# A change to a kernel

A Trainium2 kernel in raw Bass. Each change is traced through the code before it is run; then its result is given, and at the end why.

## The inputs

The reference program's inputs, by name, type and shape:

~~~text
L0_attn_x: float32 [4, 1024, 128]
L0_attn_Wq: float32 [2, 128, 128]
L0_attn_Wk: float32 [128, 128]
L0_attn_Wv: float32 [128, 128]
L0_attn_Wo: float32 [128, 256]
L0_ffn_wg1: float32 [128, 32]
L0_ffn_bg1: float32 [32]
L0_ffn_wg2: float32 [32, 40]
L0_ffn_bg2: float32 [40]
L0_ffn_We: float32 [20, 128, 128]
L0_ffn_be: float32 [20, 128]
L1_attn_W_in: float32 [384, 128]
L1_attn_W_out: float32 [128, 128]
L1_attn_ln_g: float32 [128]
L1_attn_ln_b: float32 [128]
L1_ffn_w1: float32 [4, 128, 512]
L1_ffn_b1: float32 [4, 512]
L1_ffn_w2: float32 [4, 512, 128]
L1_ffn_b2: float32 [4, 128]
L1_ffn_wr: float32 [128, 4]
L1_ffn_br: float32 [4]
L2_attn_q_w: float32 [128, 128]
L2_attn_q_b: float32 [128]
L2_attn_k_w: float32 [128, 128]
L2_attn_k_b: float32 [128]
L2_attn_v_w: float32 [128, 128]
L2_attn_v_b: float32 [128]
L2_attn_out_w: float32 [128, 128]
L2_attn_out_b: float32 [128]
L2_attn_rel_emb: float32 [32, 16]
L2_attn_grep_w: float32 [8, 8]
L2_attn_grep_b: float32 [8]
L2_attn_grep_a: float32 [16]
L2_ffn_w_q: float32 [2048, 128]
L2_ffn_keys: float32 [8, 32, 2, 128]
L2_ffn_expert_down: float32 [1024, 128]
L2_ffn_expert_up: float32 [1024, 128]
L2_ffn_norm_w: float32 [128]
L3_attn_A: float32 [64, 64]
L3_attn_Bm: float32 [128, 64]
L3_attn_W_imp: float32 [128, 64]
L3_attn_W_router: float32 [64, 128]
L3_attn_compress: float32 [64, 128, 128]
L3_attn_K: float32 [4096, 128]
L3_attn_V: float32 [4096, 128]
L3_ffn_gate_w: float32 [8, 128]
L3_ffn_expert_bias: float32 [8]
L3_ffn_w_up: float32 [8, 176, 128]
L3_ffn_w_down: float32 [8, 128, 176]
L3_ffn_shared_w_up: float32 [176, 128]
L3_ffn_shared_w_down: float32 [128, 176]
~~~

## The kernel

This version passes the check below. Parts that the changes do not touch are left out, as marked.

~~~python
from contextlib import ExitStack
import concourse.bass as bass
from concourse import mybir
import numpy as np
F32 = mybir.dt.float32
BF16 = mybir.dt.bfloat16
U32 = mybir.dt.uint32
ALU = mybir.AluOpType
ACT = mybir.ActivationFunctionType
AX = mybir.AxisListType
P = 128
B = 4
T = 1024
TILES = T // P
HALF = 512
HALVES = T // HALF
# ... lines 17 to 35 stand in the diff
        self.claimed += 1
        self.free.wait(pe, it, max(0, n + 1 - len(self.banks)))
        return self.banks[n % len(self.banks)]
    def filled(self, matmul):
        self.full.by(matmul)
    def take(self, eng, it):
        n = self.taken
        self.taken += 1
        self.full.wait(eng, it, n + 1)
        return self.banks[n % len(self.banks)]
    def emptied(self, instruction):
        self.free.by(instruction)
    def settle(self, eng, it):
        self.free.wait(eng, it, self.taken)
    def close(self):
        assert self.claimed == self.taken == self.per, (self.claimed, self.taken, self.per)
class Steps:
    def __init__(self, eng, sem):
        self.eng, self.sem, self.n = eng, sem, 0
# ... lines 55 to 57 left out
    def settle(self):
        if self.n:
            self.eng.wait_ge(self.sem, self.n)
# ... lines 61 to 63 left out
    def restart(self):
        self.settle()
        if self.n:
            self.eng.sem_clear(self.sem)
        self.n = 0
def bare(eng, passed):
    eng.sem_inc(passed, 1)
class Room:
    def __init__(self, ctx, nc, stage):
        self.ctx, self.nc, self.stage, self.sems = ctx, nc, stage, []
# ... lines 74 to 80 stand in the diff
        return self.ctx.enter_context(self.nc.psum_tensor(f"{self.stage}_{name}", shape, dtype))
    def sem(self, name):
# ... lines 83 to 92 stand in the diff
        last = pe.transpose(bank[:, i * P:(i + 1) * P], tile, ident)
    ring.filled(last)
# ... lines 95 to 115 left out
def split_in_three(steps, eng, whole, parts, rest):
    steps.link(eng.tensor_copy(parts(0), whole))
    steps.link(eng.tensor_tensor(rest, whole, parts(0), ALU.subtract))
    steps.link(eng.tensor_copy(parts(1), rest))
    return eng.tensor_tensor(parts(2), rest, parts(1), ALU.subtract)
def causal_attention_stage(nc, x_in, x_out, c):
    HEADS = 2
    UNITS = TILES
    PAIRS = [(u + 2) // 2 for u in range(UNITS)]
    with ExitStack() as ctx:
        m = Room(ctx, nc, "att")
# ... lines 127 to 142 left out
        neg_max = m.sb("neg_max", [P, 2, HEADS]); row_sum = m.sb("row_sum", [P, UNITS, HEADS])
# ... lines 144 to 150 left out
        to_act = [m.psum(f"to_act{i}", [P, HALF]) for i in range(2)]
# ... lines 152 to 164 stand in the diff
        def rotation_bank(n): return 2 * (n + 1)
        def output_bank(u): return HALVES * 6 + 2 * u + 1
        moments_ready = m.event("moments_ready", UNITS)
        rstd_ready = m.event("rstd_ready", UNITS)
        y_ready = m.event("y_ready", 1)
        dve_steps, pool_steps = m.sem("dve_steps"), m.sem("pool_steps")
# ... lines 171 to 177 stand in the diff
                sp.dma_start(dst[:], src).then_inc(consts.sem, 16)
            def next_batch(b, following):
                if following is not None:
                    A.free.wait(sp, b, xT_bank(HALVES - 1))
                    bare(sp, passed)
                    x_proj_in.by(sp.dma_start(x_proj[:], x_in[following]))
                y_ready.wait(sp, b, 1)
                bare(sp, passed)
                if following is not None:
                    x_res_in.by(sp.dma_start(x_res[:], x_in[following]))
                stored.by(sp.dma_start(x_out[b], y[:]))
            x_proj_in.by(sp.dma_start(x_proj[:], x_in[0]))
            x_res_in.by(sp.dma_start(x_res[:], x_in[0]))
# ... lines 191 to 197 stand in the diff
            pool.memset(power[:], -0.5).then_inc(built, 1)
# ... lines 199 to 203 left out
            with pool.Fori(0, B) as b:
                n = 0
                for g in range(HALVES):
                    cols = slice(g * HALF, (g + 1) * HALF)
                    for out in (qT[:, 0, cols], qT[:, 1, cols], kT[:, cols]):
                        V.free.wait(pool, b, rotation_bank(n))
                        rotated.by(pool.tensor_tensor(out, turned[:, n % 2, 0, :], turned[:, n % 2, 1, :], ALU.add))
                        n += 1
                for u in range(UNITS):
# ... lines 213 to 218 left out
        def _(act):
            with act.Fori(0, B) as b:
# ... lines 221 to 229 left out
                def exps(u):
                    s, keys = u % 2, (u + 1) * P
                    for h in range(HEADS):
                        maxed.wait(act, b, u * HEADS + h + 1)
                        exped.by(act.activation(probs[:, s, h, 0:keys], scores[:, h, 0:keys], ACT.Exp,
# ... lines 235 to 237 left out
                for u in range(UNITS):
                    if u + 1 < UNITS:
# ... lines 240 to 250 left out
        def _(dve):
            steps = Steps(dve, dve_steps)
            dve.wait_ge(consts.sem, 16 * len(loads))
            with dve.Fori(0, B) as b:
                n = 0
                for g in range(HALVES):
                    cols = slice(g * HALF, (g + 1) * HALF)
                    for cos, sin in ((cos_q, sin_q), (cos_q, sin_q), (cos_k, sin_k)):
                        rotated.wait(dve, b, max(0, n - 1))
# ... lines 260 to 274 left out
                def residual(u):
                    s = u % 2
                    exped.wait(dve, b, (u + 1) * HEADS)
# ... lines 278 to 292 left out
                for u in range(UNITS):
                    if u + 1 < UNITS:
                        maxes(u + 1)
                    if u == 1:
                        stored.wait(dve, b, 0)
# ... lines 298 to 308 left out
        def _(pe):
            pe.wait_ge(consts.sem, 16 * len(loads))
            pe.wait_ge(built, 4)
            with pe.Fori(0, B) as b:
# ... lines 313 to 328 left out
                def score(u):
                    rotated.wait(pe, b, 3 * (u // PER_HALF + 1))
                    for h in range(HEADS):
                        exped.wait(pe, b, max(0, (u - 1) * HEADS + h + 1))
# ... lines 333 to 341 left out
                def transpose_probs(u):
                    for j in range(PAIRS[u]):
                        bank = A.claim(pe, b)
                        if j == 0:
                            exped.wait(pe, b, (u + 1) * HEADS)
# ... lines 347 to 368 left out
                for u in range(UNITS):
                    if u + 1 < UNITS:
# ... lines 371 to 375 left out
                project(UNITS - 1)
        A.close(); V.close()
def gelu_gated_experts_stage(nc, x_in, x_out, c):
    E, H = 20, 32
    LAG = 3
    with ExitStack() as ctx:
        m = Room(ctx, nc, "moe0")
# ... lines 383 to 401 left out
        to_act = [m.psum(f"to_act{i}", [P, HALF]) for i in range(2)]
# ... lines 403 to 409 stand in the diff
        def hT_bank(g): return HALVES + g + 1
# ... lines 411 to 415 left out
        shifted_ready = m.event("shifted_ready", 1)
# ... lines 417 to 430 stand in the diff
                sp.dma_start(dst[:], src).then_inc(consts.sem, 16)
            def next_batch(b, following):
                y_ready.wait(sp, b, 1)
                bare(sp, passed)
                if following is not None:
                    x_loaded.by(sp.dma_start(x[:], x_in[following]))
                stored.by(sp.dma_start(x_out[b], y[:]))
            x_loaded.by(sp.dma_start(x[:], x_in[0]))
# ... lines 439 to 445 stand in the diff
            pool.memset(power[:], -0.5).then_inc(built, 1)
# ... lines 447 to 459 left out
        def _(act):
            with act.Fori(0, B) as b:
# ... lines 462 to 474 left out
                for g in range(HALVES):
                    summed.wait(act, b, g + 1)
                    if g:
                        V.full.wait(act, b, output_bank(g - 1))
                    yT_ready.by(act.activation(yT[:], sums[:, g, :], ACT.Copy))
        @block.vector
        def _(dve):
# ... lines 482 to 484 left out
            with dve.Fori(0, B) as b:
# ... lines 486 to 495 left out
                steps.link(dve.tensor_reduce(total[:], exps[:], AX.X, ALU.add))
# ... lines 497 to 500 left out
                def finish(g):
# ... lines 502 to 508 left out
                    if g == 0:
                        stored.wait(dve, b, 0)
# ... lines 511 to 521 left out
        def _(pe):
            pe.wait_ge(consts.sem, 16 * len(loads))
            pe.wait_ge(built, 6)
            with pe.Fori(0, B) as b:
                x_loaded.wait(pe, b, 1)
# ... lines 527 to 549 left out
                def put_back(g):
                    bank = V.claim(pe, b)
                    yT_ready.wait(pe, b, g + 1)
# ... lines 553 to 555 left out
                for g in range(HALVES):
                    A.free.wait(pe, b, gT_f_bank(g))
                    yT_ready.wait(pe, b, 0)
# ... lines 559 to 573 left out
def linear_attention_stage(nc, x_in, x_out, c):
# ... lines 575 to 577 left out
    with ExitStack() as ctx:
        m = Room(ctx, nc, "lin")
# ... lines 580 to 593 left out
        y = m.sb("y", [P, TILES, P])
# ... lines 595 to 601 stand in the diff
        def kqv_bank(t): return HALVES + t + 1
# ... lines 603 to 610 left out
        y_ready = m.event("y_ready", 1)
# ... lines 612 to 618 stand in the diff
                sp.dma_start(dst[:], src).then_inc(consts.sem, 16)
            def next_batch(b, following):
                y_ready.wait(sp, b, 1)
                bare(sp, passed)
                if following is not None:
                    x_loaded.by(sp.dma_start(x[:], x_in[following]))
                stored.by(sp.dma_start(x_out[b], y[:]))
            x_loaded.by(sp.dma_start(x[:], x_in[0]))
# ... lines 627 to 633 stand in the diff
            pool.memset(power[:], -0.5).then_inc(built, 1)
# ... lines 635 to 670 left out
        def _(dve):
            steps = Steps(dve, dve_steps)
            dve.wait_ge(consts.sem, 16 * len(loads))
            with dve.Fori(0, B) as b:
                x_loaded.wait(dve, b, 1)
# ... lines 676 to 695 left out
                for g in range(HALVES):
# ... lines 697 to 708 left out
                    if g == 0:
                        stored.wait(dve, b, 0)
# ... lines 711 to 748 left out
def gelu_experts_stage(nc, x_in, x_out, c):
    E, H = 4, 512
    CHUNKS = E * H // P
    PER_EXPERT = H // P
    LAG = 2
    with ExitStack() as ctx:
        m = Room(ctx, nc, "moe1")
        w1 = m.sb("w1", [P, CHUNKS, P]); b1 = m.sb("b1", [P, CHUNKS]); w2 = m.sb("w2", [P, CHUNKS, P])
# ... lines 757 to 759 left out
        gelu_b1 = m.sb("gelu_b1", [P, CHUNKS, E])
# ... lines 761 to 772 left out
        to_act = [m.psum(f"to_act{i}", [P, HALF]) for i in range(2)]
        to_dve = [m.psum("to_dve", [P, HALF])]
        outs = [m.psum(f"outs{i}", [P, HALF]) for i in range(PER_HALF)]
# ... lines 776 to 782 stand in the diff
        def xT_bank(g): return g + 1
# ... lines 784 to 791 left out
        y_ready = m.event("y_ready", 1)
# ... lines 793 to 799 stand in the diff
                sp.dma_start(dst[:], src).then_inc(consts.sem, 16)
            def next_batch(b, following):
                y_ready.wait(sp, b, 1)
                bare(sp, passed)
                if following is not None:
                    x_loaded.by(sp.dma_start(x[:], x_in[following]))
                stored.by(sp.dma_start(x_out[b], y[:]))
            x_loaded.by(sp.dma_start(x[:], x_in[0]))
# ... lines 808 to 814 stand in the diff
            pool.memset(power[:], -0.5).then_inc(built, 1)
# ... lines 816 to 824 left out
        def _(act):
# ... lines 826 to 830 left out
            with act.Fori(0, B) as b:
# ... lines 832 to 836 left out
                for n in range(HALVES * CHUNKS):
                    bank = A.take(act, b)
                    ch = n % CHUNKS
# ... lines 840 to 845 left out
        def _(dve):
# ... lines 847 to 851 left out
            dve.sem_inc(ready, 1)
            dve.wait_ge(consts.sem, 16 * len(loads))
            dve.wait_ge(idle_full, 1)
            steps.link(dve.tensor_tensor(idle[:], to_dve[0][0:E, 0:P], b2[:], ALU.add))
            steps.link(dve.tensor_tensor(offset[:], b2[:], idle[:], ALU.subtract))
            dve.sem_inc(idle_ready, 1)
# ... lines 858 to 861 left out
            dve.sem_inc(built, 1)
            with dve.Fori(0, B) as b:
# ... lines 864 to 881 left out
                for g in range(HALVES):
# ... lines 883 to 887 left out
                    banks = [O.take(dve, b) for _ in range(PER_HALF)]
# ... lines 889 to 901 left out
                    if g == 0:
                        stored.wait(dve, b, 0)
# ... lines 904 to 909 left out
        def _(pe):
# ... lines 911 to 919 left out
            with pe.Fori(0, B) as b:
                x_loaded.wait(pe, b, 1)
# ... lines 922 to 928 left out
                banks = []
                for n in range(HALVES * CHUNKS + LAG):
# ... lines 931 to 942 left out
                    if n >= LAG:
                        g, ch = divmod(n - LAG, CHUNKS)
                        e, k = divmod(ch, PER_EXPERT)
                        if ch == 0:
                            banks = [O.claim(pe, b) for _ in range(PER_HALF)]
                        A.free.wait(pe, b, hT_bank(n - LAG))
                        for i in range(PER_HALF):
                            ins = pe.matmul(banks[i][:, e * P:(e + 1) * P],
                                            hT[:, (n - LAG) % (LAG + 1), i * P:(i + 1) * P], w2[:, ch, :],
                                            start=k == 0, stop=k == PER_EXPERT - 1)
                            if ch == CHUNKS - 1:
                                O.filled(ins)
                        if ch == CHUNKS - 1:
# ... lines 956 to 964 left out
def across_batches_attention_stage(nc, x_in, x_out, c):
    HEADS, D = 16, 8
    U = 2
    S = B
# ... lines 969 to 971 left out
    with ExitStack() as ctx:
        m = Room(ctx, nc, "rel")
# ... lines 974 to 990 left out
        to_act = [m.psum(f"to_act{i}", [P, HALF]) for i in range(3)]
# ... lines 992 to 998 stand in the diff
        def cT_bank(u): return U + u + 1
# ... lines 1000 to 1011 left out
        loads = [(w[:, 0:3 * P], c["w"]), (qw[:], c["qw"]), (bias[:, 0:3 * P], c["bias"]), (qb[:], c["qb"]),
                 (rep[:], c["rep"]), (head_mask[:], c["head_mask"]), (grep_b[:], c["grep_b"]),
                 (grep_a[:], c["grep_a"]), (pbias[:], c["pbias"]), (out_b[:], c["out_b"]), (wo[:], c["wo"]),
# ... lines 1015 to 1021 stand in the diff
                sp.dma_start(dst, src).then_inc(consts.sem, 16)
            def load(i):
                for u in range(U):
                    sp.dma_start(x[:, u], tiles_in[i * U + u]).then_inc(x_loaded.sem, 16)
            def next_tiles(i, following):
# ... lines 1027 to 1030 left out
                for u in range(U):
                    sp.dma_start(tiles_out[i * U + u], y[:, u]).then_inc(stored.sem, 16)
            load(0)
# ... lines 1034 to 1040 stand in the diff
                spread(probs[:, u * S + i, :, :], 3, D),
                qkv[:, u, :, V0:V0 + P].rearrange("p j (h d) -> p j h d", d=D), ALU.mult)
        @block.gpsimd
        def _(pool):
# ... lines 1045 to 1048 left out
            with pool.Fori(0, TILES // U) as it:
                for u in range(U):
                    x_loaded.wait(pool, it, 1)
# ... lines 1052 to 1076 left out
        def _(dve):
            steps = Steps(dve, dve_steps)
            dve.wait_ge(consts.sem, 16 * len(loads))
            steps.link(dve.tensor_reduce(rep2[:], rep[:].rearrange("p (a e) -> p a e", a=2), AX.X, ALU.add))
# ... lines 1081 to 1084 left out
            steps.do(dve.tensor_reduce(grep_b2[:], grep_b[:].rearrange("p (a e) -> p a e", a=2), AX.X, ALU.add))
            dve.wait_ge(gates_full, 1)
            steps.do(dve.tensor_scalar(w[:, G0:COLS], to_dve[0][:, 0:2 * HEADS], SCALE, None, ALU.mult))
            steps.link(dve.tensor_scalar(bias[:, G0:COLS], to_dve[1][:, 0:2 * HEADS], SCALE, None, ALU.mult))
# ... lines 1089 to 1091 left out
            dve.sem_inc(built, 1)
            with dve.Fori(0, TILES // U) as it:
# ... lines 1094 to 1144 left out
                stored.wait(dve, it, 0)
# ... lines 1146 to 1153 left out
        def _(pe):
# ... lines 1155 to 1157 left out
            pe.matmul(to_dve[0][:, 0:2 * HEADS], qw[:], flat, start=True, stop=True)
            pe.matmul(to_dve[1][:, 0:2 * HEADS], qb[:], flat, start=True, stop=True).then_inc(gates_full, 1)
            pe.wait_ge(built, 3)
            with pe.Fori(0, TILES // U) as it:
                x_loaded.wait(pe, it, 1)
# ... lines 1163 to 1180 left out
def product_keys_stage(nc, x_in, x_out, c):
    HEADS, KEYS, TOP, E = 8, 32, 8, 1024
    CHUNKS = E // P
# ... lines 1184 to 1186 left out
    UNITS = TILES * HEADS
    ON_POOL = (1, 4, 6)
    SLOTS = 3
    with ExitStack() as ctx:
        m = Room(ctx, nc, "pk")
        wq = m.sb("wq", [P, 2 * HEADS, P]); keys = m.sb("keys", [P, 2 * HEADS, KEYS])
        w_sim = m.sb("w_sim", [P, SIMS])
        down = m.sb("down", [P, E]); up = m.sb("up", [P, CHUNKS, P]); gain = m.sb("gain", [P, 1])
# ... lines 1195 to 1200 left out
        gelu = m.sb("gelu", [P, HALVES, CHUNKS, HALF])
# ... lines 1202 to 1206 left out
        weighed = m.sb("weighed", [P, 2, CHUNKS, P])
# ... lines 1208 to 1210 left out
        to_act = [m.psum(f"to_act{i}", [P, HALF]) for i in range(2)]
        weights = [m.psum(f"weights{i}", [P, CHUNKS * P]) for i in range(2)]
# ... lines 1213 to 1219 stand in the diff
        def xnT_bank(g): return g + 1
# ... lines 1221 to 1228 left out
        over_ready = m.event("over_ready", UNITS)
        level_ready = m.event("level_ready", UNITS)
# ... lines 1231 to 1237 left out
        on_dve = [n for n in range(UNITS) if n % HEADS not in ON_POOL]
        on_pool = [n for n in range(UNITS) if n % HEADS in ON_POOL]
# ... lines 1240 to 1243 left out
        def wait_shifted(eng, b, n):
            if n % HEADS in ON_POOL:
                shifted_pool_ready.wait(eng, b, on_pool.index(n) + 1)
            else:
                shifted_ready.wait(eng, b, on_dve.index(n) + 1)
        def wait_summed(eng, b, n):
            t, h = divmod(n, HEADS)
            if h == HEADS - 1:
                C.full.wait(eng, b, t + 1)
            else:
                summed.wait(eng, b, t * (HEADS - 1) + h + 1)
        def shift(eng, n):
# ... lines 1256 to 1262 stand in the diff
                sp.dma_start(dst[:], src).then_inc(consts.sem, 16)
            def next_batch(b, following):
                y_ready.wait(sp, b, 1)
                bare(sp, passed)
                if following is not None:
                    x_loaded.by(sp.dma_start(x[:], x_in[following]))
                stored.by(sp.dma_start(x_out[b], y[:]))
            x_loaded.by(sp.dma_start(x[:], x_in[0]))
# ... lines 1271 to 1277 stand in the diff
            pool.memset(power[:], -0.5).then_inc(built, 1)
# ... lines 1279 to 1301 left out
        def _(act):
            act.wait_ge(consts.sem, 16 * len(loads))
            steps = Steps(act, act_steps)
            with act.Fori(0, B) as b:
                x_loaded.wait(act, b, 1)
# ... lines 1307 to 1316 left out
                def gelus(count, first):
                    for n in range(first, first + count):
                        g, ch = divmod(n, CHUNKS)
                        bank = A.take(act, b)
                        A.emptied(act.activation(gelu[:, g, ch, :], bank[:], ACT.Gelu))
                gelus(CHUNKS, 0)
                for n in range(UNITS):
                    t, h = divmod(n, HEADS)
                    if h == 0 and t < PER_HALF:
                        gelus(CHUNKS // PER_HALF, CHUNKS + t * CHUNKS // PER_HALF)
# ... lines 1327 to 1331 left out
        def _(dve):
            steps = Steps(dve, dve_steps)
            dve.wait_ge(sim_full, 1)
            dve.tensor_copy(w_sim[:], to_dve[0][:]).then_inc(sim_ready, 1)
            with dve.Fori(0, B) as b:
                x_loaded.wait(dve, b, 1)
# ... lines 1338 to 1370 left out
                def weigh(t):
                    bank = C.take(dve, b)
                    g, at = divmod(t, PER_HALF)
                    if at == 0:
                        A.free.wait(dve, b, gelu_bank((g + 1) * CHUNKS - 1))
# ... lines 1376 to 1383 left out
                def normalise(g):
                    tiles = slice(g * PER_HALF, (g + 1) * PER_HALF)
                    rstd_ready.wait(dve, b, g + 1)
                    if g == 0:
                        stored.wait(dve, b, 0)
# ... lines 1389 to 1415 left out
        def _(pe):
# ... lines 1417 to 1421 left out
            with pe.Fori(0, B) as b:
# ... lines 1423 to 1436 left out
                def project_up(t):
# ... lines 1438 to 1441 left out
                    for ch in range(CHUNKS):
                        ins = pe.matmul(state["bank"][:, i * P:(i + 1) * P], weighed[:, t % 2, ch, :], up[:, ch, :],
                                        start=ch == 0, stop=ch == CHUNKS - 1)
                    if i == PER_HALF - 1:
                        V.filled(ins)
                project_down(CHUNKS, 0)
                for t in range(TILES):
                    if t < PER_HALF:
                        project_down(CHUNKS // PER_HALF, CHUNKS + t * CHUNKS // PER_HALF)
                    bank = C.claim(pe, b)
                    for h in range(HEADS):
# ... lines 1453 to 1455 left out
                        for part in (over, level):
                            for ch in range(CHUNKS):
# ... lines 1458 to 1469 left out
def top_keys_stage(nc, x_in, x_out, c):
    STATE, NEURONS, KEYS, TOP = 64, 64, 4096, 8
    CHUNKS = KEYS // HALF
    LEVELS = T.bit_length() - 1
    COLS = NEURONS + B
    PAIR = 2
    SQRT_WIDTH = float(P) ** 0.5
    with ExitStack() as ctx:
        m = Room(ctx, nc, "tk")
# ... lines 1479 to 1484 left out
        x = m.sb("x", [P, PAIR, TILES, P]); xT = m.sb("xT", [P, B, T]); xT_now = m.sb("xT_now", [P, T])
# ... lines 1486 to 1499 left out
        y = m.sb("y", [P, TILES, P])
# ... lines 1501 to 1510 stand in the diff
        now_ready = m.event("now_ready", 1)
        chain_full, chain_ready, exp_ready = m.sem("chain_full"), m.sem("chain_ready"), m.sem("exp_ready")
# ... lines 1513 to 1527 stand in the diff
        dve_steps, pool_steps, act_steps = m.sem("dve_steps"), m.sem("pool_steps"), m.sem("act_steps")
# ... lines 1529 to 1535 left out
        def pieces(l):
            cols = T >> (l + 1)
            per = max(1, HALF // cols)
            return [(b0, min(per, B)) for b0 in range(0, B, min(per, B))]
        def source(l):
            return u if l == 0 else folded[(l - 1) % 2]
        def piece(l, b0, n):
            cols = T >> (l + 1)
            src = source(l)[:, b0:b0 + n, 0:2 * cols].rearrange("s b (c two) -> s b c two", two=2)
# ... lines 1545 to 1551 stand in the diff
                x_loaded[s].by(sp.dma_start(x[:, s], x_in[s]))
            for dst, src in loads:
# ... lines 1554 to 1564 stand in the diff
                if following is not None:
                    r_ready.wait(sp, b, HALVES)
                    bare(sp, passed)
                    x_again.by(sp.dma_start(x[:, 0], x_in[following]))
                y_ready.wait(sp, b, 1)
                bare(sp, passed)
                stored.by(sp.dma_start(x_out[b], y[:]))
# ... lines 1572 to 1578 stand in the diff
            pool.memset(power[:], -0.5).then_inc(built, 1)
# ... lines 1580 to 1583 left out
            with pool.Fori(0, B) as b:
                def mix(t):
                    slot = t % 2
                    scaled.wait(pool, b, t + 1)
                    steps.link(pool.tensor_tensor(halved[:], values[:, slot, 0:4, :], values[:, slot, 4:8, :], ALU.add))
                    steps.link(pool.tensor_tensor(halved[:, 0:2, :], halved[:, 0:2, :], halved[:, 2:4, :], ALU.add))
                    if t == 0:
                        r_ready.wait(pool, b, 0)
# ... lines 1592 to 1596 left out
                for t in range(TILES):
                    slot = t % 2
                    index_ready.wait(pool, b, t + 1)
# ... lines 1600 to 1612 left out
        def _(act):
            act.wait_ge(consts.sem, 16 * len(loads))
            with act.Fori(0, B // PAIR) as bb:
                for s in range(PAIR):
                    for g in range(HALVES):
                        bank = X.take(act, bb)
                        X.emptied(act.activation(xT[:, bb * PAIR + s, g * HALF:(g + 1) * HALF], bank[:], ACT.Copy))
            X.free.wait(act, B // PAIR, 0)
            with act.Fori(0, B) as b:
                L.full.wait(act, b, 0)
# ... lines 1623 to 1629 left out
            with act.Fori(0, B) as b:
                S.full.wait(act, b, 0)
# ... lines 1632 to 1647 left out
                for t in range(TILES):
                    for ch in range(CHUNKS):
                        bank = S.take(act, b)
                        if ch == 0:
                            index_ready.wait(act, b, max(0, t - 1))
# ... lines 1653 to 1658 left out
        def _(dve):
# ... lines 1660 to 1665 left out
            U.free.wait(dve, B // PAIR, 0)
            done = 0
            for l in range(LEVELS):
                if l + 1 < LEVELS:
                    dve.wait_ge(power_full, l + 1)
                    dve.tensor_copy(a_pow[:, l, :], to_act[2][0:STATE, 0:STATE]).then_inc(power_ready, 1)
                    dve.tensor_copy(aT_pow[:, l, :], to_act[2][0:STATE, STATE:2 * STATE]).then_inc(power_ready, 1)
# ... lines 1673 to 1681 left out
            dve.tensor_copy(router[:, NEURONS:COLS], to_act[3][:, 0:B]).then_inc(router_ready, 1)
# ... lines 1683 to 1690 left out
            L.free.wait(dve, B, 0)
# ... lines 1692 to 1702 left out
            dve.tensor_reduce(imp_sum[:], imp[:], AX.X, ALU.add).then_inc(chain_ready, 1)
# ... lines 1704 to 1708 left out
            dve.tensor_copy(neuron[:], to_dve[2][0:NEURONS, 0:B]).then_inc(chain_ready, 1)
# ... lines 1710 to 1715 left out
            dve.tensor_copy(squeeze[:], to_dve[0][:].rearrange("p (r b) -> p b r", b=B)).then_inc(squeeze_ready, 1)
# ... lines 1717 to 1719 left out
            with dve.Fori(0, B) as b:
                S.full.wait(dve, b, 0)
                squeeze_now_ready.by(dve.tensor_copy(squeeze_now[:], squeeze[:, b, :]))
                def select(t):
                    slot = t % 2
                    S.free.wait(dve, b, HALVES + (t + 1) * CHUNKS)
                    if t < 2:
                        scaled.wait(dve, b, 0)
                    else:
                        scaled.wait(dve, b, t - 1)
# ... lines 1730 to 1737 left out
                def finish(g):
                    tiles = slice(g * PER_HALF, (g + 1) * PER_HALF)
                    mixed_ready.wait(dve, b, (g + 1) * PER_HALF)
                    x_again.wait(dve, b, 1)
                    r_ready.by(dve.tensor_tensor(r[:], mixed[:, tiles, :], x[:, 0, tiles, :], ALU.add))
                    r_ready.wait(dve, b, g + 1)
                    moments_ready.by(norm_stats(steps, dve, r[:], stats[:], moments[:]))
                def normalise(g):
                    tiles = slice(g * PER_HALF, (g + 1) * PER_HALF)
                    rstd_ready.wait(dve, b, g + 1)
                    if g == 0:
                        stored.wait(dve, b, 0)
# ... lines 1750 to 1760 left out
        def _(pe):
            pe.wait_ge(consts.sem, 16 * len(loads))
            with pe.Fori(0, B // PAIR) as bb:
                for s in range(PAIR):
                    x_loaded[s].wait(pe, bb, 1)
# ... lines 1766 to 1768 left out
                    for g in range(HALVES):
                        bank = U.claim(pe, bb)
                        X.free.wait(pe, bb, s * HALVES + g + 1)
# ... lines 1772 to 1774 left out
            U.free.wait(pe, B // PAIR, 0)
            X.free.wait(pe, B // PAIR, 0)
# ... lines 1777 to 1794 left out
            pe.matmul(to_act[3][:, 0:B], w_imp[:], folded[(LEVELS - 1) % 2][:, :, 0], start=True, stop=True).then_inc(fold_full, 1)
# ... lines 1796 to 1805 left out
            L.free.wait(pe, B, 0)
# ... lines 1807 to 1812 left out
            pe.matmul(to_dve[1][:, 0:B], ones[:], imp_sum[:], start=True, stop=True).then_inc(chain_full, 1)
            pe.wait_ge(chain_ready, 5)
            for b in range(B):
                for t in range(TILES):
                    ins = pe.matmul(to_dve[2][0:NEURONS, b:b + 1], pref[:, b, t, :], share[:, b, t:t + 1], start=t == 0,
# ... lines 1818 to 1820 left out
            pe.matmul(to_dve[3][0:NEURONS, 0:B], ones_n[:], neuron[:], start=True, stop=True).then_inc(chain_full, 1)
            pe.wait_ge(big.sem, 16 * len(big_loads))
            pe.wait_ge(chain_ready, 7)
            for n in range(P):
                ins = pe.matmul(to_dve[0][:, n * B:(n + 1) * B], compress[:, n, :], neuron[:], start=True, stop=True)
            ins.then_inc(squeeze_full, 1)
            with pe.Fori(0, B) as b:
# ... lines 1828 to 1832 left out
                for t in range(TILES):
                    for ch in range(CHUNKS):
# ... lines 1835 to 1839 left out
        X.close(); U.close(); L.close(); S.close()
def routed_experts_stage(nc, x_in, x_out, c):
    E, HIDDEN = 8, 176
    TAIL = HIDDEN - P
    PAIRS = E // 2
    PARTS = 3
    UNITS = HALVES * PAIRS
    PER_UNIT = 3
    with ExitStack() as ctx:
        m = Room(ctx, nc, "moe3")
# ... lines 1850 to 1863 left out
        scaled = m.sb("scaled", [P, 4, HALF], BF16)
# ... lines 1865 to 1869 left out
        to_act = [m.psum(f"to_act{i}", [P, HALF]) for i in range(2)]
        gate_bank = [m.psum("gate_bank", [P, HALF])]
        parts_bank = [m.psum("parts_bank", [PARTS * E, T], BF16)]
# ... lines 1873 to 1879 stand in the diff
        W = m.ring("W", scores_wide, 2 * UNITS)
        O = m.ring("O", outs, HALVES)
# ... lines 1882 to 1885 left out
        hidden_ready = m.event("hidden_ready", UNITS * PER_UNIT)
# ... lines 1887 to 1890 left out
        loads = [(gate, c["gate"]), (bias, c["bias"]), (up32, c["up"]), (up_tail32, c["up_tail"]), (down32, c["down"]),
                 (down_tail32, c["down_tail"]), (shared_up, c["shared_up"]), (shared_down, c["shared_down"]),
# ... lines 1893 to 1899 stand in the diff
                sp.dma_start(dst[:], src).then_inc(consts.sem, 16)
            def next_batch(b, following):
                y_ready.wait(sp, b, 1)
                bare(sp, passed)
                if following is not None:
                    x_loaded.by(sp.dma_start(x[:], x_in[following]))
                stored.by(sp.dma_start(x_out[b], y[:]))
            x_loaded.by(sp.dma_start(x[:], x_in[0]))
# ... lines 1908 to 1914 stand in the diff
            pool.memset(power[:], -0.5).then_inc(built, 1)
# ... lines 1916 to 1929 left out
        def _(act):
            act.wait_ge(consts.sem, 16 * len(loads))
            with act.Fori(0, B) as b:
# ... lines 1933 to 1941 left out
                bank = L.take(act, b)
                L.emptied(act.activation(partsT[:], bank[:], ACT.Copy))
                for n in range(UNITS * PER_UNIT):
# ... lines 1945 to 1950 left out
        def _(dve):
# ... lines 1952 to 1955 left out
            with dve.Fori(0, B) as b:
# ... lines 1957 to 1966 left out
                def scale(u):
                    g = u // PAIRS
                    for k in range(2):
                        bank = W.take(dve, b)
                        W.emptied(dve.tensor_tensor(scaled[:, (2 * u + k) % 4, :], bank[:], xT[:, g * HALF:(g + 1) * HALF],
# ... lines 1972 to 1984 left out
                def normalise(g):
                    rstd_ready.wait(dve, b, g + 1)
                    if g == 0:
                        stored.wait(dve, b, 0)
                    return norm_apply(dve, y[:, g * PER_HALF:(g + 1) * PER_HALF, :], r[:], moments[:], rstd[:])
                scale(0)
                for u in range(UNITS):
                    if u + 1 < UNITS:
                        if u >= 1:
                            A.full.wait(dve, b, relu_bank(u * PER_UNIT - 1))
# ... lines 1995 to 2005 left out
        def _(pe):
            pe.wait_ge(consts.sem, 16 * len(loads))
            pe.wait_ge(cast, len(casts))
            with pe.Fori(0, B) as b:
                x_loaded.wait(pe, b, 1)
# ... lines 2011 to 2040 left out
                L.free.wait(pe, b, 1)
# ... lines 2042 to 2130 left out
def arrays_experts1(i):
    E, H = 4, 512
# ... lines 2133 to 2140 left out
    HEADS, D, S = 16, 8, B
# ... lines 2142 to 2155 left out
def arrays_product_keys(i):
    HEADS, DK, KEYS = 8, 128, 32
# ... lines 2158 to 2219 left out
~~~

## The check

Each version is built for the chip and then run in the instruction-level simulator with its race detector on. The run must end, and the outputs must be finite and agree with the reference within bounds. A version can fail by a data race, a semaphore race, a deadlock, NaN or inf, wrong values, a read of memory that it has not written, or a refusal by the build. The simulator fills memory that was never written with NaN and refuses most reads of bytes that still belong to an earlier tile.

## Change 1, to the kernel above

~~~diff
--- before.py
+++ after.py
@@ -17,19 +17,22 @@
 PER_HALF = HALF // P
 LN_EPS = 1e-5
 class Event:
-    def __init__(self, room, name, per, unit=1):
-        self.sem, self.per, self.unit = room.sem(name), per, unit
+    def __init__(self, room, name, per, unit=1, ahead=False):
+        self.sem, self.per, self.unit, self.ahead = room.sem(name), per, unit, int(ahead)
+        if ahead:
+            room.nc.sync.sem_inc(self.sem, unit)
     def by(self, instruction):
         return instruction.then_inc(self.sem, self.unit)
     def wait(self, eng, it, k):
         if isinstance(it, int) and it * self.per + k == 0:
             return
-        eng.wait_ge(self.sem, (it * self.per + k) * self.unit)
+        assert isinstance(it, int) or k + self.ahead > 0, self.sem
+        eng.wait_ge(self.sem, (it * self.per + k + self.ahead) * self.unit)
 class Ring:
-    def __init__(self, room, name, banks, per):
+    def __init__(self, room, name, banks, per, ahead=False):
         self.banks, self.per = banks, per
-        self.full = Event(room, name + "_full", per)
-        self.free = Event(room, name + "_free", per)
+        self.full = Event(room, name + "_full", per, ahead=ahead)
+        self.free = Event(room, name + "_free", per, ahead=True)
         self.claimed = self.taken = 0
     def claim(self, pe, it):
         n = self.claimed
@@ -74,7 +77,9 @@
         ctx.callback(self.release)
     def release(self):
         self.nc.clear_and_free_semaphores(self.sems)
+    def begin(self):
         self.nc.all_engine_barrier()
+        return self.ctx.enter_context(self.nc.Block())
     def sb(self, name, shape, dtype=F32):
         return self.ctx.enter_context(self.nc.sbuf_tensor(f"{self.stage}_{name}", shape, dtype))
     def psum(self, name, shape, dtype=F32):
@@ -83,10 +88,10 @@
         sem = self.nc.alloc_semaphore(f"{self.stage}_{name}")
         self.sems.append(sem)
         return sem
-    def event(self, name, per, unit=1):
-        return Event(self, name, per, unit)
-    def ring(self, name, banks, per):
-        return Ring(self, name, banks, per)
+    def event(self, name, per, unit=1, ahead=False):
+        return Event(self, name, per, unit, ahead)
+    def ring(self, name, banks, per, ahead=False):
+        return Ring(self, name, banks, per, ahead)
 def transpose_tiles(pe, ring, it, tiles, ident):
     bank = ring.claim(pe, it)
     for i, tile in enumerate(tiles):
@@ -152,13 +157,13 @@
         to_dve = [m.psum(f"to_dve{i}", [P, HALF]) for i in range(2)]
         consts = m.event("consts", 0, 16); built = m.sem("built"); passed = m.sem("passed")
         x_proj_in = m.event("x_proj_in", 1, 16); x_res_in = m.event("x_res_in", 1, 16)
-        stored = m.event("stored", 1, 16)
+        stored = m.event("stored", 1, 16, ahead=True)
         A = m.ring("A", to_act, HALVES * 2 + sum(PAIRS))
         V = m.ring("V", to_dve, HALVES * 6 + UNITS * 2)
-        rotated = m.event("rotated", HALVES * 3)
+        rotated = m.event("rotated", HALVES * 3, ahead=True)
         scored = m.event("scored", UNITS * HEADS)
         maxed = m.event("maxed", UNITS * HEADS)
-        exped = m.event("exped", UNITS * HEADS)
+        exped = m.event("exped", UNITS * HEADS, ahead=True)
         def xT_bank(g): return g + 1
         def v_bank(g): return HALVES + g + 1
         def pT_bank(u): return 2 * HALVES + sum(PAIRS[:u + 1])
@@ -171,7 +176,7 @@
         loads = [(wq, c["wq"]), (wqr, c["wqr"]), (wk, c["wk"]), (wkr, c["wkr"]), (wv, c["wv"]), (wo, c["wo"]),
                  (cos_q, c["cos_q"]), (sin_q, c["sin_q"]), (cos_k, c["cos_k"]), (sin_k, c["sin_k"]),
                  (ident, c["ident"]), (mask_f, c["mask"])]
-        block = ctx.enter_context(nc.Block())
+        block = m.begin()
         @block.sync
         def _(sp):
             for dst, src in loads:
@@ -191,7 +196,7 @@
             with sp.Fori(0, B - 1) as b:
                 next_batch(b, b + 1)
             next_batch(B - 1, None)
-            sp.wait_ge(stored.sem, 16 * B)
+            stored.wait(sp, B, 0)
         @block.gpsimd
         def _(pool):
             steps = Steps(pool, pool_steps)
@@ -403,7 +408,7 @@
         to_dve = [m.psum(f"to_dve{i}", [P, HALF]) for i in range(3)]
         sums = m.psum("sums", [P, HALVES, HALF])
         consts = m.event("consts", 0, 16); built = m.sem("built"); passed = m.sem("passed")
-        x_loaded = m.event("x_loaded", 1, 16); stored = m.event("stored", 1, 16)
+        x_loaded = m.event("x_loaded", 1, 16); stored = m.event("stored", 1, 16, ahead=True)
         A = m.ring("A", to_act, HALVES * 3 + 1)
         V = m.ring("V", to_dve, 1 + HALVES * (E + 1))
         def xT_bank(g): return g + 1
@@ -417,14 +422,14 @@
         exps_ready = m.event("exps_ready", 1)
         parts_ready = m.event("parts_ready", 1)
         summed = m.event("summed", HALVES)
-        yT_ready = m.event("yT_ready", HALVES)
+        yT_ready = m.event("yT_ready", HALVES, ahead=True)
         moments_ready = m.event("moments_ready", HALVES)
         rstd_ready = m.event("rstd_ready", HALVES)
         y_ready = m.event("y_ready", 1)
         dve_steps, pool_steps = m.sem("dve_steps"), m.sem("pool_steps")
         loads = [(wg1, c["wg1"]), (bg1, c["bg1"]), (wg2, c["wg2"]), (we, c["we"]), (be, c["be"]),
                  (lay_f, c["lay"]), (join_f, c["join"]), (ident, c["ident"])]
-        block = ctx.enter_context(nc.Block())
+        block = m.begin()
         @block.sync
         def _(sp):
             for dst, src in loads:
@@ -439,7 +444,7 @@
             with sp.Fori(0, B - 1) as b:
                 next_batch(b, b + 1)
             next_batch(B - 1, None)
-            sp.wait_ge(stored.sem, 16 * B)
+            stored.wait(sp, B, 0)
         @block.gpsimd
         def _(pool):
             steps = Steps(pool, pool_steps)
@@ -595,7 +600,7 @@
         to_act = [m.psum(f"to_act{i}", [P, HALF]) for i in range(4)]
         to_dve = [m.psum(f"to_dve{i}", [P, HALF]) for i in range(2)]
         consts = m.event("consts", 0, 16); built = m.sem("built"); passed = m.sem("passed")
-        x_loaded = m.event("x_loaded", 1, 16); stored = m.event("stored", 1, 16)
+        x_loaded = m.event("x_loaded", 1, 16); stored = m.event("stored", 1, 16, ahead=True)
         A = m.ring("A", to_act, HALVES + TILES + HALVES)
         V = m.ring("V", to_dve, 1 + HALVES)
         def xnT_bank(g): return g + 1
@@ -612,7 +617,7 @@
         dve_steps, pool_steps = m.sem("dve_steps"), m.sem("pool_steps")
         loads = [(w_in, c["w_in"]), (w_out, c["w_out"]), (gain, c["gain"]), (shift, c["shift"]),
                  (cos, c["cos"]), (sin, c["sin"]), (ident, c["ident"])]
-        block = ctx.enter_context(nc.Block())
+        block = m.begin()
         @block.sync
         def _(sp):
             for dst, src in loads:
@@ -627,7 +632,7 @@
             with sp.Fori(0, B - 1) as b:
                 next_batch(b, b + 1)
             next_batch(B - 1, None)
-            sp.wait_ge(stored.sem, 16 * B)
+            stored.wait(sp, B, 0)
         @block.gpsimd
         def _(pool):
             steps = Steps(pool, pool_steps)
@@ -776,7 +781,7 @@
         consts = m.event("consts", 0, 16); built = m.sem("built"); passed = m.sem("passed")
         gelu_b1_ready, idle_full, idle_ready, idle_all_full, ready = (
             m.sem(n) for n in ("gelu_b1_ready", "idle_full", "idle_ready", "idle_all_full", "ready"))
-        x_loaded = m.event("x_loaded", 1, 16); stored = m.event("stored", 1, 16)
+        x_loaded = m.event("x_loaded", 1, 16); stored = m.event("stored", 1, 16, ahead=True)
         A = m.ring("A", to_act, 2 * HALVES + HALVES * CHUNKS)
         V = m.ring("V", to_dve, 1 + HALVES)
         O = m.ring("O", outs, TILES)
@@ -793,7 +798,7 @@
         dve_steps, pool_steps = m.sem("dve_steps"), m.sem("pool_steps")
         loads = [(w1, c["w1"]), (b1, c["b1"]), (w2, c["w2"]), (b2, c["b2"]), (wr, c["wr"]), (br, c["br"]),
                  (ident, c["ident"])]
-        block = ctx.enter_context(nc.Block())
+        block = m.begin()
         @block.sync
         def _(sp):
             for dst, src in loads:
@@ -808,7 +813,7 @@
             with sp.Fori(0, B - 1) as b:
                 next_batch(b, b + 1)
             next_batch(B - 1, None)
-            sp.wait_ge(stored.sem, 16 * B)
+            stored.wait(sp, B, 0)
         @block.gpsimd
         def _(pool):
             steps = Steps(pool, pool_steps)
@@ -992,7 +997,7 @@
         to_dve = [m.psum(f"to_dve{i}", [P, HALF]) for i in range(4)]
         consts = m.event("consts", 0, 16); built = m.sem("built"); passed = m.sem("passed")
         gates_full = m.sem("gates_full"); blocks_ready = m.sem("blocks_ready")
-        x_loaded = m.event("x_loaded", 1, 16 * U); stored = m.event("stored", 1, 16 * U)
+        x_loaded = m.event("x_loaded", 1, 16 * U); stored = m.event("stored", 1, 16 * U, ahead=True)
         A = m.ring("A", to_act, 2 * U)
         V = m.ring("V", to_dve, U * S + U)
         def xT_bank(u): return u + 1
@@ -1015,7 +1020,7 @@
                  (ident[:], c["ident"])]
         tiles_in = x_in.rearrange("s p t d -> t p s d")
         tiles_out = x_out.rearrange("s p t d -> t p s d")
-        block = ctx.enter_context(nc.Block())
+        block = m.begin()
         @block.sync
         def _(sp):
             for dst, src in loads:
@@ -1034,7 +1039,7 @@
             with sp.Fori(0, TILES // U - 1) as i:
                 next_tiles(i, i + 1)
             next_tiles(TILES // U - 1, None)
-            sp.wait_ge(stored.sem, 16 * TILES)
+            stored.wait(sp, TILES // U, 0)
         def products_of_values(eng, u, i):
             return eng.tensor_tensor(
                 product[:, u, i, :].rearrange("p (j h d) -> p j h d", j=S, d=D),
@@ -1213,7 +1218,7 @@
         to_dve = [m.psum(f"to_dve{i}", [P, HALF]) for i in range(2)]
         consts = m.event("consts", 0, 16); built = m.sem("built"); passed = m.sem("passed")
         sim_full = m.sem("sim_full"); sim_ready = m.sem("sim_ready")
-        x_loaded = m.event("x_loaded", 1, 16); stored = m.event("stored", 1, 16)
+        x_loaded = m.event("x_loaded", 1, 16); stored = m.event("stored", 1, 16, ahead=True)
         A = m.ring("A", to_act, HALVES + TILES + HALVES * CHUNKS)
         C = m.ring("C", weights, TILES)
         V = m.ring("V", to_dve, HALVES)
@@ -1256,7 +1261,7 @@
             t, h = divmod(n, HEADS)
             return eng.tensor_tensor(shifted_of(n).rearrange("p (i j) -> p i j", j=KEYS),
                                      spread(s1[:, t % 2, h, :], 2, KEYS), spread(sims[:, t, h, 1, :], 1, KEYS), ALU.add)
-        block = ctx.enter_context(nc.Block())
+        block = m.begin()
         @block.sync
         def _(sp):
             for dst, src in loads:
@@ -1271,7 +1276,7 @@
             with sp.Fori(0, B - 1) as b:
                 next_batch(b, b + 1)
             next_batch(B - 1, None)
-            sp.wait_ge(stored.sem, 16 * B)
+            stored.wait(sp, B, 0)
         @block.gpsimd
         def _(pool):
             steps = Steps(pool, pool_steps)
@@ -1501,10 +1506,10 @@
         to_act = [m.psum(f"to_act{i}", [P, HALF]) for i in range(4)]
         to_dve = [m.psum(f"to_dve{i}", [P, HALF]) for i in range(4)]
         consts = m.event("consts", 0, 16); big = m.event("big", 0, 16); built = m.sem("built"); passed = m.sem("passed")
-        x_loaded = [m.event(f"x_loaded{i}", 1, 16) for i in range(PAIR)]; x_again = m.event("x_again", 1, 16); stored = m.event("stored", 1, 16)
+        x_loaded = [m.event(f"x_loaded{i}", 1, 16) for i in range(PAIR)]; x_again = m.event("x_again", 1, 16); stored = m.event("stored", 1, 16, ahead=True)
         X = m.ring("X", to_act, PAIR * HALVES)
         U = m.ring("U", to_dve, PAIR * HALVES)
-        L = m.ring("L", to_dve, HALVES)
+        L = m.ring("L", to_dve, HALVES, ahead=True)
         power_full, power_ready = m.sem("power_full"), m.sem("power_ready")
         fold_full, fold_ready = m.sem("fold_full"), m.sem("fold_ready")
         router_ready = m.sem("router_ready")
@@ -1513,15 +1518,15 @@
         squeeze_full, squeeze_ready = m.sem("squeeze_full"), m.sem("squeeze_ready")
         tile_now_ready = m.event("tile_now_ready", 1)
         squeeze_now_ready = m.event("squeeze_now_ready", 1)
-        S = m.ring("S", to_act, HALVES + TILES * CHUNKS)
+        S = m.ring("S", to_act, HALVES + TILES * CHUNKS, ahead=True)
         best_ready = m.event("best_ready", TILES)
-        index_ready = m.event("index_ready", TILES)
+        index_ready = m.event("index_ready", TILES, ahead=True)
         weight_ready = m.event("weight_ready", TILES)
         weight_final = m.event("weight_final", TILES)
         gathered = [m.event(f"gathered{i}", TOP * TILES // 2, 16) for i in range(2)]
-        scaled = m.event("scaled", TILES)
+        scaled = m.event("scaled", TILES, ahead=True)
         mixed_ready = m.event("mixed_ready", TILES)
-        r_ready = m.event("r_ready", HALVES)
+        r_ready = m.event("r_ready", HALVES, ahead=True)
         moments_ready = m.event("moments_ready", HALVES)
         rstd_ready = m.event("rstd_ready", HALVES)
         y_ready = m.event("y_ready", 1)
@@ -1545,7 +1550,7 @@
             return src[:, :, :, 0], src[:, :, :, 1], folded[l % 2][:, b0:b0 + n, 0:cols]
         PIECES = sum(len(pieces(l)) for l in range(LEVELS))
         FOLD_BANKS = 2
-        block = ctx.enter_context(nc.Block())
+        block = m.begin()
         @block.sync
         def _(sp):
             for s in range(PAIR):
@@ -1554,11 +1559,11 @@
                 sp.dma_start(dst, src).then_inc(consts.sem, 16)
             for dst, src in big_loads:
                 sp.dma_start(dst, src).then_inc(big.sem, 16)
-            with sp.Fori(1, B // PAIR) as bb:
+            with sp.Fori(0, B // PAIR - 1) as bb:
                 for s in range(PAIR):
-                    X.full.wait(sp, bb, (s + 1 - PAIR) * HALVES)
+                    X.full.wait(sp, bb, (s + 1) * HALVES)
                     bare(sp, passed)
-                    x_loaded[s].by(sp.dma_start(x[:, s], x_in[bb * PAIR + s]))
+                    x_loaded[s].by(sp.dma_start(x[:, s], x_in[(bb + 1) * PAIR + s]))
             X.full.wait(sp, B // PAIR, 0)
             x_again.by(sp.dma_start(x[:, 0], x_in[0]))
             def next_batch(b, following):
@@ -1572,7 +1577,7 @@
             with sp.Fori(0, B - 1) as b:
                 next_batch(b, b + 1)
             next_batch(B - 1, None)
-            sp.wait_ge(stored.sem, 16 * B)
+            stored.wait(sp, B, 0)
         @block.gpsimd
         def _(pool):
             steps = Steps(pool, pool_steps)
@@ -1873,7 +1878,7 @@
         scores_wide = [m.psum(f"scores_wide{i}", [P, HALF]) for i in range(2)]
         outs = [m.psum(f"outs{i}", [P, HALF]) for i in range(HALVES)]
         consts = m.event("consts", 0, 16); built = m.sem("built"); passed = m.sem("passed"); cast = m.sem("cast")
-        x_loaded = m.event("x_loaded", 1, 16); stored = m.event("stored", 1, 16)
+        x_loaded = m.event("x_loaded", 1, 16); stored = m.event("stored", 1, 16, ahead=True)
         A = m.ring("A", to_act, HALVES + 2 * HALVES + UNITS * PER_UNIT)
         G = m.ring("G", gate_bank, 1)
         L = m.ring("L", parts_bank, 1)
@@ -1893,7 +1898,7 @@
                  (shared_down_tail, c["shared_down_tail"]), (lay32, c["lay"]), (ident, c["ident"])]
         casts = [(up, up32), (up_tail, up_tail32), (down, down32), (down_tail, down_tail32), (lay, lay32),
                  (ident16, ident)]
-        block = ctx.enter_context(nc.Block())
+        block = m.begin()
         @block.sync
         def _(sp):
             for dst, src in loads:
@@ -1908,7 +1913,7 @@
             with sp.Fori(0, B - 1) as b:
                 next_batch(b, b + 1)
             next_batch(B - 1, None)
-            sp.wait_ge(stored.sem, 16 * B)
+            stored.wait(sp, B, 0)
         @block.gpsimd
         def _(pool):
             steps = Steps(pool, pool_steps)
~~~

### Trace

1. The hunks, in order.
   - `Event` gains `ahead`. When it is set, `room.nc.sync.sem_inc(self.sem, unit)` is issued at construction, waits add `self.ahead`, and an assert refuses a looped wait whose target can be 0.
   - `Ring` passes `ahead` to `full`; `free` is always ahead.
   - `Room.release` keeps `clear_and_free_semaphores` and loses its barrier. `begin()` holds the barrier and opens the Block.
   - `Room.event` and `Room.ring` pass `ahead` on.
   - Attention: `stored`, `rotated`, `exped` ahead; `m.begin()`; final `stored.wait(sp, B, 0)`.
   - Gated experts: `stored`, `yT_ready` ahead. Linear, gelu experts, product keys, routed experts: `stored` ahead. All use `begin` and the new final wait.
   - Across batches: `stored` (unit 32) ahead; final wait with `TILES // U`.
   - Top keys: `stored`, `L`, `S`, `index_ready`, `scaled`, `r_ready` ahead; the reload loop moves from `Fori(1, B // PAIR)` to `Fori(0, B // PAIR - 1)`.
   - No SBUF or PSUM shape changes.

2. Arithmetic of an ahead wait. The old target was (it*per+k)*unit; the new one is one unit higher, and the semaphore starts one unit higher. For `stored.wait(dve, b, 0)` with unit 16: b=0 needs 16, met by the early increment; b=1 needs 32, met by the first store; b=3 needs 64. The final wait needs (4+0+1)*16 = 80, and the supply is 16+4*16 = 80. This agrees.

3. Across batches: unit 32, per 1. The early increment is 32. Each trip issues two stores of 16. The final wait is (4+1)*32 = 160, and the supply is 32+8*16 = 160. The old constant `16 * TILES` = 128 was the same without the 32. This agrees.

4. Rings: does the extra unit let a bank be claimed early? `self.free.wait(pe, it, max(0, n + 1 - len(self.banks)))` with two banks: n=0 and n=1 at it=0 return, since `it` may be an int, or wait for 1 in a loop. n=2 waits for 2, meaning one real `emptied` plus the early unit. For it=1, n=0 the target is per+1, meaning all the previous trip's banks are emptied. The shift cancels everywhere the method is used. `take` waits for n+1, at least 1, so an un-ahead `full` passes the assert.

5. Can the new assert fire on a printed line? Looped waits with k=0 are the `free` wait in `claim` with `max(0, n + 1 - len(self.banks))`, `rotated` with `max(0, n - 1)`, `exped` with `max(0, ...)`, `stored`, `yT_ready.wait(pe, b, 0)`, `L.full.wait(act, b, 0)`, `S.full.wait(act, b, 0)`, the DVE's `S.full`, `scaled.wait(dve, b, 0)`, `index_ready` with `max(0, t - 1)` and `r_ready.wait(pool, b, 0)`. All of these are ahead. Waits such as `U.free.wait(dve, B // PAIR, 0)` and `X.full.wait(sp, B // PAIR, 0)` take an int. Left-out waits cannot be judged. The printed ones close.

6. Reload loop of top keys. B // PAIR is 2, so the old loop ran bb=1 only, with target 4+(s-1)*2, which is 2 for s=0 and 4 for s=1. The new loop runs bb=0, target (s+1)*2 = 2 and 4, source `x_in[(bb + 1) * PAIR + s]` = 2 and 3. The old source was 1*2+s, again 2 and 3. The same transfers wait on the same values, and the old negative k (-2) at s=0 is gone.

7. Does a raw wait bypass the offset? The printed raw waits name `consts.sem` and `big.sem`, which are not ahead; the raw `stored.sem` waits were all replaced. The raw `then_inc(stored.sem, 16)` is only an increment. This closes.

8. A DMA semaphore that starts at 16. The Trainium skill's page on DMA says a DMA semaphore should be dedicated, 0 at first DMA use, and waited for in multiples of 16. `stored` now holds 16 or 32 before its first store. The counts stay multiples of 16 and the targets account for it, so the arithmetic is safe. Whether the build objects is not shown, and no failure is derived from it.

9. Order of the early increment against its waits inside a stage. The increments are issued by `nc.sync` as events are constructed; then `begin()` runs `self.nc.all_engine_barrier()` before the Block. Every wait in the Block therefore follows the sync engine's passage through that barrier. Within one stage this is ordered.

10. Order of the early increment against the previous stage's clear. `ctx.callback(self.release)` is registered in the Room's constructor, before the Block enters the same `ExitStack`, so it runs last: Block exit first, then the clear. The old sequence across stages was clear, barrier, then next stage's Block. The new one is clear, next stage's `alloc_semaphore` and `sync.sem_inc`, then barrier. Nothing printed lies between the clear and the increments.

11. Can both touch the same hardware semaphore? `clear_and_free_semaphores(self.sems)` returns the numbers to the pool, and the next `Room.sem` calls `self.nc.alloc_semaphore`. There are 256 per core; nine stages each make some dozens, so reuse of a freed number in the next stage is natural. The first stage has no predecessor; the second is the first exposed one.

12. Which engine performs the clear? The body of the builder's method is not printed. The call names no engine, while the increment names `nc.sync`. If the clear is issued on sync, program order on that queue puts it before the increment. If it is issued on another engine, nothing orders the two: the Trainium skill's architecture page states that each engine has its own instruction stream and that they synchronize only through semaphores. The barrier that formerly stood directly behind the clear supplied that order for the whole next stage; it now comes after the increment.

13. Consequence under a clear on another engine. Example: the next stage's ring `free` receives sync's +1, then the late clear sets it to 0. PE's first wait for 1 in the loop then has no supplier, since no bank can be emptied before it is filled, and it would hang. With the clear first, the value is 1 and all is well. Both orders are allowed, so a detector that checks increments against clears reports it whichever happens. The increments and the clear are not data accesses, so it is not a data race.

14. Does anything else keep the order? Block exit comes before the clear, so it cannot order what follows it. The stage's `settle` waits also precede it. The following barrier joins all engines only after both operations. The suspicion in step 12 stays open on one fact, the clear's engine; the moved barrier is the only printed protection and it moved to the wrong side.

15. Weighing. The offsets, totals and the shifted loop all balance. The one weakened order is between `clear_and_free_semaphores` of one stage and the next stage's early `sync.sem_inc` on recycled semaphores. It is met at the second stage, and would be reported as a semaphore race before the hang it can cause. A pass requires the clear to sit on sync or the numbers not to be reused. The forecast is a semaphore race, with doubt from the unseen builder method.

Verdict before the run: it fails with a semaphore race (chance of passing: 36 in 100).

### Result

The version failed with a semaphore race.

~~~text
SemaphoreRace: SP (I-1216) increments semaphore 104:moe0_stored from 0 to 16 but is not ordered after Pool (I-1215), which cleared it: on hardware the increment may land before that and be discarded.
~~~

## Trying a fix

Steps 10 to 12 found this fault. Pool's I-1215 is the clear whose engine step 12 left open; SP's I-1216 is the early increment of `moe0_stored`, semaphore 104, from 0 to 16. The barrier has to stand between them again, for every stage, so `release` gets it back.

~~~diff
--- before.py
+++ after.py
@@ -78,4 +78,5 @@
     def release(self):
         self.nc.clear_and_free_semaphores(self.sems)
+        self.nc.all_engine_barrier()
     def begin(self):
         self.nc.all_engine_barrier()
~~~

SP reaches the next stage's `sem_inc` only through a barrier that Pool enters after its clear, the order in which the passing version relied on the barrier for its own increments. The barrier in `begin` still puts the early units before every Block. No count or allocation moves. The cost is one more barrier per stage. The remaining risk is a fault in the ahead counts or left-out waits, which the early stop at the second stage may have hidden. Chance of passing: 88 in 100.

The patched version passed the check.

The pass confirms that a barrier behind the clear satisfies the check, and that no further fault in the ahead counts showed; the patched version was not run on a chip. The patch cures the fault with more order than needed: all engines meet, where only SP has to follow Pool. It gives up the change's single explicit `all_engine_barrier()` call per stage boundary. The line `room.nc.sync.sem_inc(self.sem, unit)` is another place to supply that order.

## Why change 1 failed

The rule is that an increment of a recycled semaphore must be ordered after the clear that recycles it. The Trainium skill's architecture page gives the ground: each engine runs its own instruction stream, and engines synchronize only through semaphores. Before the change, `self.nc.all_engine_barrier()` directly behind the clear protected these lines, and no increment was made at construction.

A chip could be harmed: the message says that the increment may "be discarded". If the 16 were lost, `stored.wait(dve, b, 0)` at b=0 would wait for 16 while the first store waits on `y_ready`, a likely hang (not run).

The trace in hindsight. The forecast was right. Step 10 decided it by setting the moved barrier behind the early increment; step 12 left the clear's engine open, and the message settles it as Pool.

Step 7 is false in "The printed raw waits name `consts.sem` and `big.sem`": `built`, `idle_full`, `gates_full`, `power_full` and others are waited on raw too. They are plain semaphores without an early unit, so its conclusion holds.

Step 11 is false in "nine stages": eight stage functions are printed. Its "some dozens" is a guess, and reuse of freed numbers was an inference, which the message bears out for semaphore 104: Pool cleared it, and SP then raised it as `moe0_stored`.

Step 13's example of a lost ring `free` unit was not run. Step 8's doubt about a DMA semaphore that starts above 0 stays open for the chip; the patched version keeps that start.

To carry over. When a change adds a semaphore increment at set-up or moves a barrier, find the engine that last clears that recycled semaphore and check that the same queue, a semaphore wait or a barrier orders the clear before the increment.
